# A change to a kernel

A Trainium2 kernel in raw Bass. Each change is traced through the code before it is run; then its result is given, and at the end why.

## The inputs

The reference program's inputs, by name, type and shape:

~~~text
x: float32 [64, 128, 128]
ctx_512: float32 [64, 77, 64]
L0_attn_W_in: float32 [512, 128]
L0_attn_b_in: float32 [512]
L0_attn_W_x: float32 [40, 256]
L0_attn_b_x: float32 [40]
L0_attn_W_dt: float32 [256, 8]
L0_attn_b_dt: float32 [256]
L0_attn_A_log: float32 [256, 16]
L0_attn_D: float32 [256]
L0_attn_W_out: float32 [128, 256]
L0_attn_b_out: float32 [128]
L0_xattn_ln1_g: float32 [128]
L0_xattn_ln1_b: float32 [128]
L0_xattn_ln2_g: float32 [128]
L0_xattn_ln2_b: float32 [128]
L0_xattn_a1_wq: float32 [16, 128, 32]
L0_xattn_a1_wk: float32 [16, 128, 32]
L0_xattn_a1_wv: float32 [16, 128, 32]
L0_xattn_a1_li1_w: float32 [512, 128]
L0_xattn_a1_li1_b: float32 [128]
L0_xattn_a1_lnx_g: float32 [128]
L0_xattn_a1_lnx_b: float32 [128]
L0_xattn_a1_lny_g: float32 [128]
L0_xattn_a1_lny_b: float32 [128]
L0_xattn_a1_ln3_g: float32 [128]
L0_xattn_a1_ln3_b: float32 [128]
L0_xattn_a1_li2_w: float32 [128, 512]
L0_xattn_a1_li2_b: float32 [512]
L0_xattn_a1_li3_w: float32 [512, 128]
L0_xattn_a1_li3_b: float32 [128]
L0_xattn_a2_wq: float32 [16, 128, 32]
L0_xattn_a2_wk: float32 [16, 64, 32]
L0_xattn_a2_wv: float32 [16, 64, 32]
L0_xattn_a2_li1_w: float32 [512, 128]
L0_xattn_a2_li1_b: float32 [128]
L0_xattn_a2_lnx_g: float32 [128]
L0_xattn_a2_lnx_b: float32 [128]
L0_xattn_a2_lny_g: float32 [64]
L0_xattn_a2_lny_b: float32 [64]
L0_xattn_a2_ln3_g: float32 [128]
L0_xattn_a2_ln3_b: float32 [128]
L0_xattn_a2_li2_w: float32 [128, 512]
L0_xattn_a2_li2_b: float32 [512]
L0_xattn_a2_li3_w: float32 [512, 128]
L0_xattn_a2_li3_b: float32 [128]
L0_ffn_W_r: float32 [128, 128]
L0_ffn_W_k: float32 [128, 128]
L0_ffn_W_v: float32 [128, 128]
L0_ffn_mu_r: float32 [128]
L0_ffn_mu_k: float32 [128]
L1_attn_q1_w: float32 [128, 128]
L1_attn_k1_w: float32 [128, 128]
L1_attn_k2_w: float32 [128, 128]
L1_attn_gw_w: float32 [1, 8]
L1_attn_sw_w: float32 [1, 8]
L1_attn_c_proj_w: float32 [128, 128]
L1_xattn_Wq: float32 [128, 128]
L1_xattn_bq: float32 [128]
L1_xattn_Wk: float32 [64, 128]
L1_xattn_bk: float32 [128]
L1_xattn_Wv: float32 [64, 128]
L1_xattn_bv: float32 [128]
L1_xattn_Wo: float32 [128, 128]
L1_xattn_bo: float32 [128]
L1_ffn_centroids: float32 [8, 128]
L1_ffn_gamma: float32 [8, 128]
L1_ffn_beta: float32 [8, 128]
L1_ffn_W1: float32 [8, 512, 128]
L1_ffn_b1: float32 [8, 512]
L1_ffn_W2: float32 [8, 128, 512]
L1_ffn_b2: float32 [8, 128]
~~~

## The kernel

This version passes the check below. Parts that the changes do not touch are left out, as marked.

~~~python
from contextlib import ExitStack
import numpy as np
import concourse.bass as bass
from concourse import mybir
F32 = mybir.dt.float32
BF16 = mybir.dt.bfloat16
ALU = mybir.AluOpType
ACT = mybir.ActivationFunctionType
AX = mybir.AxisListType
T = 128
C = 128
P = 128
GROUP = 4
GT = GROUP * T
EPS = 1e-5
def needed(count):
    return not (isinstance(count, int) and count <= 0)
# ... lines 18 to 35 left out
    def bank(self, name):
        return self.stack.enter_context(self.nc.psum_tensor(f"{self.name}_{name}", [P, 512], F32))
# ... lines 38 to 48 left out
class Weights:
# ... lines 50 to 62 left out
    def view(self, tile, name):
        at, (rows, cols) = self.at[name]
        return tile[0:rows, at : at + cols]
# ... lines 66 to 80 left out
def ssm_phase(nc, env, name, wd, w):
# ... lines 82 to 85 left out
    with Phase(nc, name) as ph:
        wt = ph.sb("wt", [P, w.n])
        V = lambda k: w.view(wt, k)
        ident, w_in, b_in, w_x, b_x, w_dt, b_dt, a_log, d_skip, w_out, bor, pick = (V(k) for k in (
            "ident", "w_in", "b_in", "w_x", "b_x", "w_dt", "b_dt", "a_log", "d_skip", "w_out", "bor", "pick"))
# ... lines 91 to 135 left out
        def lagged(g, p, lag, slot):
            i = g * N + (p - lag)
            if isinstance(i, int) and not 0 <= i < NG * N:
                return None
            return i, (p - lag) % N, slot if p >= lag else 1 - slot
        def first(g):
# ... lines 142 to 167 left out
        def _(pe):
# ... lines 169 to 190 left out
            def step(g, slot, rng, more):
                for p in rng:
# ... lines 193 to 212 left out
                    if p == 2 and not first(g):
# ... lines 214 to 223 left out
        def _(act):
            act.wait_ge(loaded, 16)
            act.activation(nega[:, :], a_log, ACT.Exp).then_inc(setup, 1)
            def head(g, slot, p):
# ... lines 228 to 251 left out
                if p == 12:
# ... lines 253 to 255 left out
                    act.activation(spl[:, :, :], spl[:, :, :], ACT.Exp, scale=-1.0).then_inc(dt_ready, 1)
                    act.wait_ge(dt_ready, g * DT + 2)
                    act.activation(spl[:, :, :], spl[:, :, :], ACT.Ln, bias=1.0).then_inc(dt_ready, 1)
            def step(g, slot, rng, more):
                for p in rng:
                    if now := lagged(g, p, 0, slot):
# ... lines 262 to 270 left out
                        for half in range(2):
                            o = act.activation(
                                dA[:, n % 2, half * GT:(half + 1) * GT].rearrange("p (b t) -> p b t", b=GROUP)[:, :, 1:T],
                                by_batch(delta[:, s, half, :])[:, :, 1:T], ACT.Exp,
# ... lines 275 to 281 left out
        def _(dve):
            dve.wait_ge(loaded, 16)
            dve.tensor_copy(spread[:, :, :], bcast(pick, 2, P)).then_inc(setup, 1)
# ... lines 285 to 295 left out
            def step(g, slot, rng, more):
                for p in rng:
                    if p == 1 and not first(g):
# ... lines 299 to 320 left out
                    if p == 3 and not first(g):
# ... lines 322 to 326 left out
                    if p == 4 and not first(g):
# ... lines 328 to 334 left out
        def _(pool):
# ... lines 336 to 351 left out
                    pool.wait_ge(split, at + 2)
                    pool.sem_inc(mark, 1)
                    for q in (32, 64):
                        o = pool.tensor_copy(parts[q:q + 32, slot, :], rest[q:q + 32, :])
                    o.then_inc(split, 1)
                    pool.wait_ge(split, at + 3)
                    pool.tensor_tensor(rest[64:96, :], rest[64:96, :], parts[64:96, slot, :], ALU.subtract)\
                        .then_inc(split, 1)
                    pool.wait_ge(split, at + 4)
                    pool.sem_inc(mark, 1)
                    pool.tensor_copy(parts[64:96, slot, :], rest[64:96, :]).then_inc(split, 1)
                    pool.wait_ge(split, at + 5)
                if p == 14:
                    pool.wait_ge(dt_ready, (g + 1) * DT)
                    pool.tensor_tensor(dx[:, slot], delta[:, slot], xi[:, slot], ALU.mult).then_inc(dx_ready, 1)
            def step(g, slot, rng, more):
                for p in rng:
                    if now := lagged(g, p, 0, slot):
                        i, n, s = now
                        if n == 0:
                            pool.wait_ge(dx_ready, g + 1)
                        pool.wait_ge(Bs_ready, i + 1)
                        if needed(i - 1):
                            pool.wait_ge(h_ready, i - 1)
                        pool.tensor_tensor(dBx[:, n % 2, :].rearrange("p (a t) -> p a t", a=2), dx[:, s],
                                           bcast(Bs[:, n % 2, :], 1, 2), ALU.mult).then_inc(dBx_ready, 1)
                    if p == 1 and not first(g):
                        pool.tensor_tensor(xr[:, :, :], X[:, bass.ds((g - 1) * GROUP, GROUP), :], by_batch(bor), ALU.add)\
                            .then_inc(xr_ready, 1)
                    if p == 3 and not first(g):
                        pool.wait_ge(vec, g * VEC)
                        pool.sem_inc(mark, 1)
                        inv_std(pool, power[:, :], mv[:, :, :], rstd[:, :], pool_step, (g - 1) * 2)
                    if more:
                        head(g + 1, 1 - slot, p)
            run(pool, head, step)
def wide_attention_phase(nc, env, name, wd, w, kind):
    X, XB, XC, NG = env["X"], env["XB"], env["XC"], env["NG"]
    own = kind == "self"
    D = 32
    HD = 16 * D
    TK = T if own else env["S"]
    CK = C if own else env["CTX"]
    NT = HD // P
    N = NG * GROUP
    SCALE = float(D) ** -0.5
    with Phase(nc, name) as ph:
        wt = ph.sb("wt", [P, w.n])
        V = lambda k: w.view(wt, k)
        ident, wq, wk, wv, wo, bor, gx, bx, gy, by, sel = (V(k) for k in (
            "ident", "wq", "wk", "wv", "wo", "bor", "gx", "bx", "gy", "by", "sel"))
        bias_q, bias_k, bias_v = ph.sb("bias_q", [P, NT]), ph.sb("bias_k", [P, NT]), ph.sb("bias_v", [P, HD])
        pick = ph.sb("pick", [P, 4, P], BF16)
        ident16 = ph.sb("ident16", [P, P], BF16)
        ones = ph.sb("ones", [P, 32])
        xin = ph.sb("xin", [P, GROUP, C])
        xT = ph.sb("xT", [P, GT])
        qT = ph.sb("qT", [P, 2, NT, GT])
        kT = ph.sb("kT", [P, 2, NT, GROUP * TK])
        v = ph.sb("v", [P, 2, GROUP, HD])
        x1b = ph.sb("x1b", [P, 2, GROUP, C])
        stats = ph.sb("stats", [P, 2, GROUP, 6])
        mv = ph.sb("mv", [P, 2, GROUP, 2])
        rstd = ph.sb("rstd", [P, 2, GROUP])
        power = ph.sb("power", [P, GROUP])
        if own:
            y = ph.sb("y", [P, GROUP, C])
            pm = ph.sb("pm", [P, 4, GT])
        else:
            ctx_t = ph.sb("ctx_t", [P, 2, GROUP, CK])
            cT = ph.sb("cT", [P, GROUP * TK])
        nmax = ph.sb("nmax", [P, 4, 4])
        nsplit = ph.sb("nsplit", [P, 4, 32], BF16)
        nmT = ph.sb("nmT", [P, 2, T], BF16)
# ... lines 426 to 433 stand in the diff
        (loaded, bias_mm, folded, power_set, s1_mm, max_ready, split_ready, turn_mm, nmT_ready, s2_mm, exp_ready,
         mask_ready, sum_mm, ln_ready, rinv_ready, pv_mm, oT_ready, out_mm, out_read, vec, pool_step, x1_normed,
         x1_ready, xin_ready, x1b_ready, proj_mm, by_act, by_dve, xc_ready) = (ph.sem(k) for k in (
             "loaded", "bias_mm", "folded", "power_set", "s1_mm", "max_ready", "split_ready", "turn_mm",
             "nmT_ready", "s2_mm", "exp_ready", "mask_ready", "sum_mm", "ln_ready", "rinv_ready", "pv_mm",
             "oT_ready", "out_mm", "out_read", "vec", "pool_step", "x1_normed", "x1_ready", "xin_ready",
             "x1b_ready", "proj_mm", "by_act", "by_dve", "xc_ready"))
        ctx_in = [ph.sem(f"ctx_in{i}") for i in range(2)]
        mark = ph.sem("mark")
        block = ph.block()
        FOLDED = 10
        jobs = [("x", 0, "act")] + ([] if own else [("c", 0, "act")])
        jobs += [("q", j, "act") for j in range(NT)] + [("k", j, "act") for j in range(NT)]
        jobs += [("v", b, "dve") for b in range(GROUP)]
        NJ = len(jobs)
        FIRST = NJ - 3 * NT
        N_ACT = sum(e == "act" for *_, e in jobs)
        N_DVE = NJ - N_ACT
        VEC = 4 * GROUP
        POOL = 5 if own else 4
        def place(n):
            what, i, _ = jobs[n]
            if what == "x":
                return (2, 0) if own else (1, 1)
            if what == "c":
                return (1, 1)
            at = n - FIRST
            order = [(2, 1)] * 4 + [(3, 0)] * 4 + [(3, 1)] * 4 if own else \
                [(2, 0)] * 3 + [(2, 1)] * 3 + [(3, 0)] * 3 + [(3, 1)] * 3
            return order[at]
        def emptied(n, g):
            what, _, e = jobs[n]
            k = sum(x == e for *_, x in jobs[:n]) + 1
            return (by_act, g * N_ACT + k) if e == "act" else (by_dve, g * N_DVE + k)
        def bank_free(n, g):
            if n >= 2:
                return emptied(n - 2, g)
            last = NJ - 1 if (NJ - 1) % 2 == n else NJ - 2
            return emptied(last, g - 1)
        def run(eng, head, step):
            head(0, 0, None, None)
            step(0, 0, range(GROUP), NG > 1)
            if NG > 2:
                with eng.Fori(1, NG - 2, 2) as g:
                    step(g, 1, range(GROUP), True)
                    step(g + 1, 0, range(GROUP), True)
            if NG > 1:
                step(NG - 1, (NG - 1) % 2, range(GROUP), False)
            step(NG, NG % 2, range(GROUP), False)
        def lagged(g, p, lag, slot):
            n = g * GROUP + (p - lag)
            if isinstance(n, int) and not 0 <= n < N:
                return None
            return n, (g if p >= lag else g - 1), (p - lag) % GROUP, slot if p >= lag else 1 - slot
        @block.sync
        def _(sp):
            sp.dma_start(wt[:, :], wd).then_inc(loaded, 16)
            if not own:
                def fetch(g, slot):
                    if needed((g - 1) * NJ):
                        sp.wait_ge(proj_mm, (g - 1) * NJ)
                    sp.dma_start(ctx_t[0:TK, slot], env["ctx"][:, bass.ds(g * GROUP, GROUP), :]).then_inc(ctx_in[slot], 16)
                fetch(0, 0)
                fetch(1, 1)
                if NG > 2:
                    with sp.Fori(2, NG - 1, 2) as g:
                        fetch(g, 0)
                        fetch(g + 1, 1)
        @block.tensor
        def _(pe):
            pe.wait_ge(loaded, 16)
            for j in range(NT):
                pe.matmul(pj[0][:, j:j + 1], wq[:, j * P:(j + 1) * P], bx)
                pe.matmul(pj[0][:, NT + j:NT + j + 1], wk[:, j * P:(j + 1) * P], by)
            pe.matmul(pj[1][:, 0:HD], V("by128"), wv).then_inc(bias_mm, 1)
            pe.wait_ge(folded, FOLDED)
            def job(g, slot, n):
                what, i, _ = jobs[n]
                bank = pj[n % 2]
                free, count = bank_free(n, g)
                if needed(count):
                    pe.wait_ge(free, count)
                if what == "x":
                    pe.wait_ge(xin_ready, g + 1 if own else 2 * g + 1)
                    for b in range(GROUP):
                        mm = pe.transpose(bank[:, b * T:(b + 1) * T], xin[:, b, :], ident)
                elif what == "c":
                    pe.wait_ge(xin_ready, 2 * g + 2)
                    pe.sem_inc(mark, 1)
                    for b in range(GROUP):
                        mm = pe.transpose(bank[0:CK, b * TK:(b + 1) * TK], ctx_t[0:TK, slot, b, :], ident[0:TK, 0:TK])
                elif what == "q":
                    if i == 0:
                        pe.wait_ge(*emptied(0, g))
                    mm = pe.matmul(bank[:, :], wq[:, i * P:(i + 1) * P], xT[:, :])
                elif what == "k":
                    if i == 0 and not own:
                        pe.wait_ge(*emptied(1, g))
                    src = xT[:, :] if own else cT[0:CK, :]
                    mm = pe.matmul(bank[:, 0:GROUP * TK], wk[0:CK, i * P:(i + 1) * P], src)
                else:
                    src = xT[:, i * T:(i + 1) * T] if own else cT[0:CK, i * TK:(i + 1) * TK]
                    mm = pe.matmul(bank[0:TK, 0:HD], src, wv[0:CK, :])
                mm.then_inc(proj_mm, 1)
            def head(g, slot, p, at):
# ... lines 539 to 560 stand in the diff
                for p in rng:
                    if now := lagged(g, p, 0, slot):
                        n, _, b, s = now
                        if b == 0:
# ... lines 565 to 577 stand in the diff
                        if needed(n - 2):
                            pe.wait_ge(ln_ready, n - 2)
                        pe.matmul(sb[:, 0:T], nsplit[:, :, :].rearrange("p r c -> p (r c)"), ident16[:, :])\
                            .then_inc(turn_mm, 1)
                    if now := lagged(g, p, 4, slot):
                        n, _, b, s = now
                        pe.wait_ge(oT_ready, n + 1)
                        for j in range(NT):
                            mm = pe.matmul(ob[:, 0:C], oT[:, j, :], wo[:, j * C:(j + 1) * C],
                                           start=(j == 0), stop=(j == NT - 1))
# ... lines 588 to 601 stand in the diff
                        n, gv, b, s = now
                        pe.wait_ge(exp_ready, 4 * n + 4)
                        if ahead := lagged(g, p, 1, slot):
                            pe.wait_ge(nmT_ready, ahead[0] + 1)
                        if needed(n):
                            pe.wait_ge(ln_ready, n)
                        for r in range(4):
                            mm = pe.matmul(sb[32 * r:32 * r + 32, :], ones[0:TK, :], pT[0:TK, b % 2, r, :])
                        mm.then_inc(sum_mm, 1)
                        if b == 0:
                            pe.wait_ge(by_dve, (gv + 1) * N_DVE)
                        if own:
                            pe.wait_ge(mask_ready, 4 * n + 4)
                        if needed(n):
                            pe.wait_ge(out_read, n)
                        for j in range(NT):
                            for r in range(4):
                                hd = j * P + 32 * r
                                mm = pe.matmul(ob[32 * r:32 * r + 32, j * T:(j + 1) * T], v[0:TK, s, b, hd:hd + 32],
                                               (pm[0:TK, r] if own else pT[0:TK, b % 2, r])[:, j * T:(j + 1) * T])
                        mm.then_inc(pv_mm, 1)
            run(pe, head, step)
        @block.scalar
        def _(act):
            act.preload_act_table_set("natural_log_exp_and_others")
            act.wait_ge(loaded, 16)
            act.wait_ge(folded, FOLDED)
            def empty(g, slot, n):
                what, i, e = jobs[n]
                if e != "act":
                    return
                bank = pj[n % 2]
                act.wait_ge(proj_mm, g * NJ + n + 1)
                if what == "x":
                    op = act.activation(xT[:, :], bank[:, :], ACT.Identity)
# ... lines 637 to 644 stand in the diff
                op.then_inc(by_act, 1)
            def head(g, slot, p, at):
# ... lines 647 to 674 stand in the diff
                        n, _, b, s = now
                        act.wait_ge(sum_mm, n + 1)
                        if needed(n):
                            act.wait_ge(oT_ready, n)
                        act.activation(rinv[:, :], sb[:, :], ACT.Ln).then_inc(ln_ready, 1)
                        act.wait_ge(ln_ready, n + 1)
                        act.activation(rinv[:, :], rinv[:, :], ACT.Exp, scale=-1.0).then_inc(rinv_ready, 1)
            run(act, head, step)
        @block.vector
        def _(dve):
            dve.wait_ge(loaded, 16)
            dve.tensor_copy(pick[:, :, :], bcast(sel, 2, P)).then_inc(folded, 1)
            dve.tensor_copy(ident16[:, :], ident).then_inc(folded, 1)
            dve.memset(ones[:, :], 1.0).then_inc(folded, 1)
            dve.memset(nsplit[:, :, :], 0.0).then_inc(folded, 1)
            dve.wait_ge(bias_mm, 1)
            dve.tensor_scalar(bias_q[:, :], pj[0][:, 0:NT], SCALE, None, ALU.mult).then_inc(folded, 1)
            dve.tensor_copy(bias_k[:, :], pj[0][:, NT:2 * NT]).then_inc(folded, 1)
            dve.tensor_copy(bias_v[:, :], pj[1][:, 0:HD]).then_inc(folded, 1)
            dve.tensor_scalar(wq, wq, gx, None, ALU.mult).then_inc(folded, 1)
            dve.tensor_scalar(wk, wk, gy, None, ALU.mult).then_inc(folded, 1)
            dve.tensor_scalar(wv, wv, gy, None, ALU.mult).then_inc(folded, 1)
            dve.wait_ge(folded, FOLDED)
            def empty(g, slot, n):
                what, i, e = jobs[n]
                if e != "dve":
                    return
                dve.wait_ge(proj_mm, g * NJ + n + 1)
                if i == 0 and needed((g - 1) * GROUP):
                    dve.wait_ge(pv_mm, (g - 1) * GROUP)
                dve.tensor_tensor(v[0:TK, slot, i, :], pj[n % 2][0:TK, 0:HD], bias_v[0:TK, :], ALU.add)\
                   .then_inc(by_dve, 1)
            def norms(g, slot, k):
                at = lambda b: g * GROUP + b
                if own and k == 0:
                    row_stats(dve, lambda b: X[:, at(b), :], stats[:, 0], mv[:, 0], vec, g * VEC, mark)
                if own and k == 1:
                    dve.wait_ge(pool_step, g * POOL + 2)
                    if needed(g):
                        dve.wait_ge(x1_ready, g)
                    normalise(dve, lambda b: y[:, b, :], lambda b: X[:, at(b), :], mv[:, 0], rstd[:, 0])\
                        .then_inc(x1_normed, 1)
                if own and k == 2:
                    dve.wait_ge(x1_ready, g + 1)
                    row_stats(dve, lambda b: XC[:, at(b), :], stats[:, 1], mv[:, 1], vec, g * VEC + 2 * GROUP, mark)
                if own and k == 3:
                    dve.wait_ge(pool_step, g * POOL + 5)
                    if needed((g - 1) * NJ + 1):
                        dve.wait_ge(proj_mm, (g - 1) * NJ + 1)
                    normalise(dve, lambda b: xin[:, b, :], lambda b: XC[:, at(b), :], mv[:, 1], rstd[:, 1])\
                        .then_inc(xin_ready, 1)
                if not own and k == 0:
                    row_stats(dve, lambda b: XC[:, at(b), :], stats[:, 0], mv[:, 0], vec, g * VEC, mark)
                    dve.wait_ge(ctx_in[slot], 8 * (g - slot) + 16)
                    row_stats(dve, lambda b: ctx_t[0:TK, slot, b, :], stats[0:TK, 1], mv[0:TK, 1], vec,
                              g * VEC + 2 * GROUP, mark)
                if not own and k == 2:
                    dve.wait_ge(pool_step, g * POOL + 4)
                    if needed((g - 1) * NJ + 1):
                        dve.wait_ge(proj_mm, (g - 1) * NJ + 1)
                    normalise(dve, lambda b: xin[:, b, :], lambda b: XC[:, at(b), :], mv[:, 0], rstd[:, 0])\
                        .then_inc(xin_ready, 1)
                    normalise(dve, lambda b: ctx_t[0:TK, slot, b, :], lambda b: ctx_t[0:TK, slot, b, :],
                              mv[0:TK, 1], rstd[0:TK, 1])\
                        .then_inc(xin_ready, 1)
            def head(g, slot, p, at):
                if p is None:
                    for k in range(4):
                        norms(g, slot, k)
                else:
                    if p < 2 and at == 0:
                        norms(g, slot, 2 * p)
                    if p == 0 and at == 1:
                        norms(g, slot, 1)
# ... lines 749 to 758 stand in the diff
                    if now := lagged(g, p, 4, slot):
                        n, _, b, s = now
                        dve.wait_ge(pv_mm, n + 1)
                        dve.wait_ge(rinv_ready, n + 1)
                        if needed(n):
                            dve.wait_ge(out_mm, n)
                        dve.tensor_tensor(oT[:, :, :].rearrange("p j t -> p (j t)"), ob[:, :], rinv[:, :], ALU.mult)\
                            .then_inc(oT_ready, 1)
                    if own and p == 2 and more:
                        norms(g + 1, 1 - slot, 3)
                    if now := lagged(g, p, 0, slot):
# ... lines 770 to 776 stand in the diff
                        dve.wait_ge(x1b_ready, gv + 1)
                        dve.tensor_tensor(XB[:, n, :], ob[:, 0:C], x1b[:, s, b, :], ALU.add).then_inc(out_read, 1)
                    if more:
# ... lines 780 to 786 stand in the diff
                        dve.tensor_copy(nsplit[:, :, 0:4], nmax[:, :, :]).then_inc(split_ready, 1)
                        dve.wait_ge(split_ready, 2 * n + 1)
                        dve.tensor_tensor(nsplit[:, :, 4:8], nmax[:, :, :], nsplit[:, :, 0:4], ALU.subtract)\
                            .then_inc(split_ready, 1)
                    if more:
                        head(g + 1, 1 - slot, p, 1)
            run(dve, head, step)
        @block.gpsimd
        def _(pool):
            pool.memset(power[:, :], -0.5).then_inc(power_set, 1)
            pool.wait_ge(loaded, 16)
            pool.wait_ge(power_set, 1)
            def norms(g, slot, k):
                gb = bass.ds(g * GROUP, GROUP)
                if own and k == 0:
                    pool.wait_ge(vec, g * VEC + 2 * GROUP)
                    pool.sem_inc(mark, 1)
                    inv_std(pool, power[:, :], mv[:, 0], rstd[:, 0], pool_step, g * POOL)
                if own and k == 1:
                    pool.wait_ge(x1_normed, g + 1)
                    pool.tensor_tensor(y[:, :, :], y[:, :, :], by_batch(V("g1r")), ALU.mult).then_inc(pool_step, 1)
                    pool.wait_ge(pool_step, g * POOL + 3)
                    pool.sem_inc(mark, 1)
                    pool.tensor_tensor(XC[:, gb, :], y[:, :, :], by_batch(V("be1r")), ALU.add).then_inc(x1_ready, 1)
                if own and k == 2:
                    pool.wait_ge(vec, (g + 1) * VEC)
                    pool.sem_inc(mark, 1)
                    inv_std(pool, power[:, :], mv[:, 1], rstd[:, 1], pool_step, g * POOL + 3)
                if not own and k == 0:
                    pool.wait_ge(vec, g * VEC + 2 * GROUP)
                    pool.sem_inc(mark, 1)
                    inv_std(pool, power[:, :], mv[:, 0], rstd[:, 0], pool_step, g * POOL)
                    pool.wait_ge(vec, (g + 1) * VEC)
                    pool.sem_inc(mark, 1)
                    inv_std(pool, power[0:TK, :], mv[0:TK, 1], rstd[0:TK, 1], pool_step, g * POOL + 2)
            def head(g, slot, p, at):
                if p is None:
                    for k in range(4):
                        norms(g, slot, k)
                elif p == 0:
                    norms(g, slot, at)
                elif p == 1 and at == 0:
                    norms(g, slot, 2)
            def masked(n, b, pair):
                if pair == 0 and needed(n):
                    pool.wait_ge(pv_mm, n)
                for i in range(2):
                    r = 2 * pair + i
                    pool.wait_ge(exp_ready, 4 * n + r + 1)
                    pool.tensor_tensor(pm[:, r, :].rearrange("p (h t) -> p h t", h=4),
                                       pT[:, b % 2, r, :].rearrange("p (h t) -> p h t", h=4),
                                       bcast(V("mask"), 1, 4), ALU.mult).then_inc(mask_ready, 1)
            def step(g, slot, rng, more):
                for p in rng:
                    if p == 0 and not (isinstance(g, int) and g >= NG):
                        if own:
                            pool.wait_ge(x1_ready, g + 1)
                        if needed((g - 1) * GROUP):
                            pool.wait_ge(out_read, (g - 1) * GROUP)
                        pool.sem_inc(mark, 1)
                        pool.tensor_tensor(x1b[:, slot], XC[:, bass.ds(g * GROUP, GROUP), :], by_batch(bor), ALU.add)\
                            .then_inc(x1b_ready, 1)
                    if own and (now := lagged(g, p, 2, slot)):
                        n, _, b, s = now
                        masked(n, b, 0)
                    if more:
                        head(g + 1, 1 - slot, p, 0)
                    if now := lagged(g, p, 4, slot):
                        n, gv, b, s = now
                        pool.wait_ge(out_read, n + 1)
                        pool.tensor_tensor(XC[:, n, :], XC[:, n, :], XB[:, n, :], ALU.add).then_inc(xc_ready, 1)
                    if own and (now := lagged(g, p, 2, slot)):
                        n, _, b, s = now
                        masked(n, b, 1)
# ... lines 861 to 863 left out
def attention_phase(nc, env, name, wd, w, kind):
# ... lines 865 to 869 left out
    TK = T if own else env["S"]
    CK = C if own else env["CTX"]
    NT = HD // P
    SCALE = float(D) ** -0.5
    with Phase(nc, name) as ph:
        wt = ph.sb("wt", [P, w.n])
        V = lambda k: w.view(wt, k)
# ... lines 877 to 884 left out
        qT = ph.sb("qT", [P, 2, NT, GT])
        kT = ph.sb("kT", [P, 2, NT, GROUP * TK])
# ... lines 887 to 897 left out
        nmax = ph.sb("nmax", [P, 2, 4])
        probs = ph.sb("probs", [P, 4, 4, TK])
        pT = ph.sb("pT", [P, 2, 4, T])
# ... lines 901 to 905 left out
        sp_ = [ph.bank(f"scores{i}") for i in range(2)]
# ... lines 907 to 910 left out
        (loaded, bias_mm, folded, power_set, scores_mm, max_ready, exp_ready, probs_turned, pT_ready,
         pv_mm, rsum_ready, o_ready, o_turned, oT_ready, out_mm, out_read, vec, pool_step, x1_normed, x1_ready, xin_ready, x1b_ready,
         proj_mm, by_act, by_dve, km_ready, xc_ready, x_out) = (ph.sem(k) for k in (
             "loaded", "bias_mm", "folded", "power_set", "scores_mm", "max_ready", "exp_ready",
# ... lines 915 to 956 left out
        def lagged(g, p, lag, slot):
            q = g * QUADS + (p - lag)
            if isinstance(q, int) and not 0 <= q < NG * QUADS:
                return None
            return q, g * GROUP + (p - lag) // 4, (p - lag) % QUADS, slot if p >= lag else 1 - slot
# ... lines 962 to 982 left out
        def _(pe):
# ... lines 984 to 990 left out
            def job(g, slot, n):
# ... lines 992 to 1001 left out
                elif what == "c":
# ... lines 1003 to 1006 left out
                elif what == "q":
# ... lines 1008 to 1010 left out
                elif what == "k":
# ... lines 1012 to 1026 left out
            def step(g, slot, rng, more):
                for p in rng:
                    if now := lagged(g, p, 0, slot):
# ... lines 1030 to 1034 left out
                        if needed(q - 1):
                            pe.wait_ge(exp_ready, q - 1)
                        if narrow:
                            if r == 0:
                                pe.wait_ge(km_ready, n + 1)
                            mm = pe.matmul(sp_[at % 2][:, 0:4 * TK], qT[:, s, 0, b * T:(b + 1) * T],
                                           km[:, b % 2, 4 * r:4 * r + 4, :])
                        else:
                            rows = slice(32 * r, 32 * r + 32)
                            for j in range(4):
                                mm = pe.matmul(sp_[at % 2][:, j * TK:(j + 1) * TK],
                                               qT[rows, s, j, b * T:(b + 1) * T],
                                               kT[rows, s, j, b * TK:(b + 1) * TK])
                        mm.then_inc(scores_mm, 1)
                    if now := lagged(g, p, 2, slot):
                        q, n, at, s = now
                        pe.wait_ge(exp_ready, q + 1)
# ... lines 1052 to 1056 left out
                    if now := lagged(g, p, 3, slot):
# ... lines 1058 to 1063 left out
                        for j in range(4):
                            hd = head_of(r, j) * D
                            mm = pe.matmul(op_[:, hd:hd + D], pT[0:TK, at % 2, j, :], v[0:TK, s, b, hd:hd + D])
# ... lines 1067 to 1086 left out
        def _(act):
            act.wait_ge(loaded, 16)
            act.wait_ge(folded, 1 if narrow else 6)
            def empty(g, slot, n):
# ... lines 1091 to 1097 left out
                elif what == "c":
                    op = act.activation(cT[0:CK, 0, :], bank[0:CK, 0:GROUP * TK], ACT.Identity)
                elif what == "q":
                    op = act.activation(qT[:, slot, i, :], bank[:, :], ACT.Identity, bias=bias_q[:, i:i + 1], scale=SCALE)
                else:
                    op = act.activation(kT[:, slot, i, :], bank[:, 0:GROUP * TK], ACT.Identity, bias=bias_k[:, i:i + 1])
# ... lines 1104 to 1108 left out
            def step(g, slot, rng, more):
                for p in rng:
                    if now := lagged(g, p, 0, slot):
                        q, n, at, s = now
                        b, r = at // 4, at % 4
                        act.wait_ge(max_ready, q + 1)
                        if needed(q - 3):
                            act.wait_ge(probs_turned, q - 3)
                        for j in range(4):
                            h = head_of(r, j)
                            op = act.activation(probs[:, at % 4, j, :], sp_[at % 2][:, j * TK:(j + 1) * TK], ACT.Exp,
                                                bias=nmax[:, at % 2, j:j + 1], accum_out=sums[:, b % 2, h:h + 1])
                        op.then_inc(exp_ready, 1)
# ... lines 1122 to 1132 left out
        def _(dve):
# ... lines 1134 to 1190 left out
            def step(g, slot, rng, more):
                for p in rng:
                    if now := lagged(g, p, 0, slot):
                        q, n, at, s = now
                        dve.wait_ge(scores_mm, q + 1)
                        dve.tensor_reduce(nmax[:, at % 2, :], sp_[at % 2][:, 0:4 * TK].rearrange("p (h t) -> p h t", h=4),
                                          AX.X, ALU.max, negate=True).then_inc(max_ready, 1)
                    if now := lagged(g, p, 2, slot):
# ... lines 1199 to 1203 left out
                        if own:
                            op = dve.tensor_tensor(pT[0:TK, at % 2], src, bcast(V("mask"), 1, 4), ALU.mult)
                        else:
                            op = dve.tensor_copy(pT[0:TK, at % 2], src)
# ... lines 1208 to 1237 left out
        def _(pool):
# ... lines 1239 to 1276 left out
            def block_keys(n, slot, b):
                if needed(4 * (n - 1)):
                    pool.wait_ge(scores_mm, 4 * (n - 1))
                pool.tensor_tensor(km[:, b % 2], bcast(kT[:, slot, 0, b * TK:(b + 1) * TK], 1, H),
# ... lines 1281 to 1284 left out
            def step(g, slot, rng, more):
# ... lines 1286 to 1288 left out
                for p in rng:
                    if narrow and p % 4 == 1 and (now := lagged(g, p, 1, slot)):
# ... lines 1291 to 1294 left out
                        elif more:
# ... lines 1296 to 1308 left out
def mlp_phase(nc, env, name, wd, w, last):
    X, XB, XC, NG = env["X"], env["XB"], env["XC"], env["NG"]
    U = 2
    with Phase(nc, name) as ph:
        wt = ph.sb("wt", [P, w.n])
        V = lambda k: w.view(wt, k)
# ... lines 1315 to 1454 left out
def channel_mix_phase(nc, env, name, wd, w):
    X, NG = env["X"], env["NG"]
    U = 2
    with Phase(nc, name) as ph:
        wt = ph.sb("wt", [P, w.n])
        V = lambda k: w.view(wt, k)
# ... lines 1461 to 1581 left out
def linear_attention_phase(nc, env, name, wd, w):
# ... lines 1583 to 1587 left out
    with Phase(nc, name) as ph:
        wt = ph.sb("wt", [P, w.n])
        V = lambda k: w.view(wt, k)
# ... lines 1591 to 1594 left out
        qT = ph.sb("qT", [P, 2, GT])
        qs = ph.sb("qs", [P, GT])
        qmT = ph.sb("qmT", [P, 2, GT])
        kT = ph.sb("kT", [P, 2, GT])
# ... lines 1599 to 1618 left out
        s1 = [ph.bank(f"s1{i}") for i in range(2)]
        s2 = [ph.bank(f"s2{i}") for i in range(2)]
# ... lines 1621 to 1624 left out
        (loaded, power_set, xc_ready, proj_mm, by_act, by_dve, gate_mm, gate_dve, gate_act, cum_mm, vs_ready,
         zeroed, qh_ready, qmh_ready, s1_mm, a1_ready, s2_mm, a2_ready, o1_mm, o1_ready, e_ready, o2_mm, os_ready,
         os_turned, oT_ready, out_mm, out_read, vec, pool_step, x_out) = (ph.sem(n) for n in (
             "loaded", "power_set", "xc_ready", "proj_mm", "by_act", "by_dve", "gate_mm", "gate_dve", "gate_act",
             "cum_mm", "vs_ready", "zeroed", "qh_ready", "qmh_ready", "s1_mm", "a1_ready", "s2_mm", "a2_ready",
# ... lines 1630 to 1635 left out
        def lagged(g, p, lag, slot):
            q = g * QUADS + (p - lag)
            if isinstance(q, int) and not 0 <= q < NG * QUADS:
                return None
            return q, g * GROUP + (p - lag) // 4, (p - lag) % QUADS, slot if p >= lag else 1 - slot
# ... lines 1641 to 1655 left out
        def _(pe):
            pe.wait_ge(loaded, 16)
            def head(g, slot, p):
# ... lines 1659 to 1674 left out
                if p == 10:
                    pe.wait_ge(by_act, g * ACT_N + 7)
                    n = GROUP * H
                    for b in range(GROUP):
                        pe.matmul(pj[:, b * H:(b + 1) * H], xT[:, b * T:(b + 1) * T], gw)
                        mm = pe.matmul(pj[:, n + b * H:n + (b + 1) * H], kT[:, slot, b * T:(b + 1) * T], sw)
# ... lines 1681 to 1684 left out
            def step(g, slot, rng, more):
                for p in rng:
                    if now := lagged(g, p, 0, slot):
# ... lines 1688 to 1692 left out
                        pe.matmul(s1[at % 2][:, :], kT[:, s, b * T:(b + 1) * T], qh[:, b % 2, 4 * r:4 * r + 4, :])\
                            .then_inc(s1_mm, 1)
                    if now := lagged(g, p, LAG2, slot):
# ... lines 1696 to 1700 left out
                        pe.matmul(s2[at % 2][:, :], k2T[:, s, b * T:(b + 1) * T], qmh[:, b % 2, 4 * r:4 * r + 4, :])\
                            .then_inc(s2_mm, 1)
# ... lines 1703 to 1741 left out
        def _(act):
            act.wait_ge(loaded, 16)
            def head(g, slot, p):
# ... lines 1745 to 1750 left out
                if p == 2:
                    act.wait_ge(proj_mm, g * 4 + 2)
                    act.activation(kT[:, slot, :], pj[:, :], ACT.Identity).then_inc(by_act, 1)
                if p == 7:
                    act.wait_ge(by_dve, g * DVE_N + 1)
                    act.activation(k2a[:, :], k2a[:, :], ACT.Exp).then_inc(by_act, 1)
                    act.wait_ge(by_act, N + 3)
                    act.activation(k2a[:, :], k2a[:, :], ACT.Ln, bias=1.0).then_inc(by_act, 1)
                if p == 8:
                    act.wait_ge(by_act, N + 4)
                    if needed((g - 1) * QUADS):
                        act.wait_ge(s2_mm, (g - 1) * QUADS)
                    act.activation(k2T[:, slot, :], k2a[:, :], ACT.Exp, scale=-1.0).then_inc(by_act, 1)
                    act.wait_ge(proj_mm, g * 4 + 4)
                    act.activation(qT[:, slot, :], pj[:, :], ACT.Identity).then_inc(by_act, 1)
# ... lines 1766 to 1768 left out
                if p == 10:
                    act.wait_ge(gate_dve, g * GD + 2)
                    act.activation(ga[:, :, :], ga[:, :, :], ACT.Exp).then_inc(gate_act, 1)
# ... lines 1772 to 1774 left out
                    act.activation(ga[:, 1, :], ga[:, 1, :], ACT.Exp, scale=-1.0).then_inc(gate_act, 1)
                if p == 12:
                    act.wait_ge(gate_dve, g * GD + 5)
                    act.activation(gc[:, slot, :], gc[:, slot, :], ACT.Exp).then_inc(gate_act, 1)
# ... lines 1779 to 1790 left out
        def _(dve):
            dve.wait_ge(loaded, 16)
            def head(g, slot, p):
# ... lines 1794 to 1800 left out
                if p == 9:
                    dve.wait_ge(by_act, g * ACT_N + 7)
                    dve.scalar_tensor_tensor(qmT[:, slot, :], qT[:, slot, :], 1.0 / float(np.sqrt(D)), qs[:, :],
# ... lines 1804 to 1828 left out
            def step(g, slot, rng, more):
                for p in rng:
                    if now := lagged(g, p, 0, slot):
                        q, n, at, s = now
                        dve.wait_ge(s1_mm, q + 1)
                        if needed(q - 1):
                            dve.wait_ge(o1_mm, q - 1)
                        dve.tensor_tensor(a1[:, at % 2], s1[at % 2][:, :].rearrange("p (h t) -> p h t", h=4),
                                          bcast(tri, 1, 4), ALU.mult).then_inc(a1_ready, 1)
                    if now := lagged(g, p, LAG2, slot):
                        q, n, at, s = now
                        dve.wait_ge(s2_mm, q + 1)
                        if needed(q - 1):
                            dve.wait_ge(o2_mm, q - 1)
                        dve.tensor_tensor(a2[:, at % 2], s2[at % 2][:, :].rearrange("p (h t) -> p h t", h=4),
# ... lines 1844 to 1879 left out
        def _(pool):
# ... lines 1881 to 1885 left out
            def by_head(n, b, slot):
                if needed(4 * (n - 1)):
                    pool.wait_ge(s1_mm, 4 * (n - 1))
                pool.tensor_tensor(qh[:, b % 2], bcast(qT[:, slot, b * T:(b + 1) * T], 1, H), bcast(heads, 2, T),
                                   ALU.mult).then_inc(qh_ready, 1)
            def by_head2(n, b, slot):
                if needed(4 * (n - 1)):
                    pool.wait_ge(s2_mm, 4 * (n - 1))
# ... lines 1894 to 1904 left out
            def step(g, slot, rng, more):
# ... lines 1906 to 1908 left out
                for p in rng:
# ... lines 1910 to 1914 left out
                    if p % 4 == 1 and (now := lagged(g, p, 1, slot)):
# ... lines 1916 to 1919 left out
                        elif more:
# ... lines 1921 to 1929 left out
def experts_phase(nc, env, name, wd, w, out):
# ... lines 1931 to 1933 left out
    with Phase(nc, name) as ph:
        wt = ph.sb("wt", [P, w.n])
        V = lambda k: w.view(wt, k)
# ... lines 1937 to 2013 left out
        def _(pe):
# ... lines 2015 to 2051 left out
            def second(i, k):
# ... lines 2053 to 2063 left out
            def step(g, slot, more):
                pe.wait_ge(zT_ready, g + 1)
                for e in range(E):
# ... lines 2067 to 2076 left out
                    if e or not (isinstance(g, int) and g == 0):
                        second(i - 1, (e - 1) % E)
                    if more:
                        head_part(g + 1, 1 - slot, e)
            def tail(g, slot):
                second(g * E + E - 1, E - 1)
# ... lines 2083 to 2120 left out
        def _(dve):
# ... lines 2122 to 2186 left out
            def step(g, slot, more):
                for e in range(E):
# ... lines 2189 to 2200 left out
                    elif not (isinstance(g, int) and g == 0):
# ... lines 2202 to 2237 left out
def decoder_kernel(nc, dram, weights, NB, S, CTX, E, out, phases=PHASES):
# ... lines 2239 to 2268 left out
def rows(v, times=1):
# ... lines 2270 to 2273 left out
def lay_out_weights(i):
# ... lines 2275 to 2294 left out
    w.add("bor", rows(a("b_out"), GROUP))
    w.add("pick", (at[:96, None] % 32 == np.arange(32)[None, :]).astype(np.float32))
    for kind, k in (("self", "a1_"), ("cross", "a2_")):
# ... lines 2298 to 2305 left out
        w.add("bor", rows(a("li1_b"), GROUP))
# ... lines 2307 to 2312 left out
        if kind == "self":
            w.add("g1r", rows(f["L0_xattn_ln1_g"], GROUP))
            w.add("be1r", rows(f["L0_xattn_ln1_b"], GROUP))
# ... lines 2316 to 2321 left out
        m.add("b3r", rows(a("li3_b"), GROUP))
        m.add("g3", a("ln3_g")[:, None])
        m.add("be3", a("ln3_b")[:, None])
        if kind == "self":
            m.add("g2r", rows(f["L0_xattn_ln2_g"], GROUP))
            m.add("be2r", rows(f["L0_xattn_ln2_b"], GROUP))
# ... lines 2328 to 2362 left out
    w.add("bor", rows(a("bo"), GROUP))
    w.add("bq", a("bq")[:, None])
    w.add("bk", a("bk")[:, None])
    w.add("bvr", rows(a("bv")))
# ... lines 2367 to 2369 left out
    E, F, _ = a("W1").shape
# ... lines 2371 to 2378 left out
    w.add("rank", rows(np.arange(E, 0, -1).astype(np.float32)))
# ... lines 2380 to 2405 left out
~~~

## The check

Each version is built for the chip and then run in the instruction-level simulator with its race detector on. The run must end, and the outputs must be finite and agree with the reference within bounds. A version can fail by a data race, a semaphore race, a deadlock, NaN or inf, wrong values, a read of memory that it has not written, or a refusal by the build. The simulator fills memory that was never written with NaN and refuses most reads of bytes that still belong to an earlier tile.

## Change 1, to the kernel above

~~~diff
--- before.py
+++ after.py
@@ -426,8 +426,7 @@
         pT = ph.sb("pT", [P, 2, 4, GT])
         rinv = ph.sb("rinv", [P, GT])
         oT = ph.sb("oT", [P, NT, T])
-        s1 = [ph.bank(f"first{i}") for i in range(2)]
-        s2 = [ph.bank(f"second{i}") for i in range(2)]
+        sc = [ph.bank(f"scores{r}") for r in range(4)]
         ob = ph.bank("out")
         sb = ph.bank("sums")
         pj = [ph.bank(f"proj{i}") for i in range(2)]
@@ -539,22 +538,22 @@
                 for n in range(NJ):
                     if p is None or place(n) == (p, at):
                         job(g, slot, n)
-            def first_scores(n, b, s, pair):
+            def first_scores(n, b, s):
                 for j in range(NT):
-                    for i in range(2):
-                        rows = slice(32 * (2 * pair + i), 32 * (2 * pair + i) + 32)
-                        mm = pe.matmul(s1[i][:, j * TK:(j + 1) * TK], qT[rows, s, j, b * T:(b + 1) * T],
+                    for r in range(4):
+                        rows = slice(32 * r, 32 * r + 32)
+                        mm = pe.matmul(sc[r][:, j * TK:(j + 1) * TK], qT[rows, s, j, b * T:(b + 1) * T],
                                        kT[rows, s, j, b * TK:(b + 1) * TK])
                 mm.then_inc(s1_mm, 1)
-            def second_scores(n, b, s, pair):
+            def second_scores(n, b, s):
                 for j in range(NT):
-                    for i in range(2):
-                        rows = slice(32 * (2 * pair + i), 32 * (2 * pair + i) + 32)
-                        pe.matmul(s2[i][0:TK, j * T:(j + 1) * T], pick[rows, j, 0:TK], nmT[rows, b % 2, :],
+                    for r in range(4):
+                        rows = slice(32 * r, 32 * r + 32)
+                        pe.matmul(sc[r][0:TK, j * T:(j + 1) * T], pick[rows, j, 0:TK], nmT[rows, b % 2, :],
                                   start=True, stop=False)
-                    for i in range(2):
-                        rows = slice(32 * (2 * pair + i), 32 * (2 * pair + i) + 32)
-                        mm = pe.matmul(s2[i][0:TK, j * T:(j + 1) * T], kT[rows, s, j, b * TK:(b + 1) * TK],
+                    for r in range(4):
+                        rows = slice(32 * r, 32 * r + 32)
+                        mm = pe.matmul(sc[r][0:TK, j * T:(j + 1) * T], kT[rows, s, j, b * TK:(b + 1) * TK],
                                        qT[rows, s, j, b * T:(b + 1) * T], start=False, stop=True)
                 mm.then_inc(s2_mm, 1)
             def step(g, slot, rng, more):
@@ -565,13 +564,9 @@
                             pe.wait_ge(by_act, (g + 1) * N_ACT)
                         if needed(4 * n):
                             pe.wait_ge(max_ready, 4 * n)
-                        first_scores(n, b, s, 0)
-                    if now := lagged(g, p, 2, slot):
-                        n, _, b, s = now
-                        pe.wait_ge(nmT_ready, n + 1)
-                        if needed(4 * n):
-                            pe.wait_ge(exp_ready, 4 * n)
-                        second_scores(n, b, s, 0)
+                        if needed(4 * (n - 2)):
+                            pe.wait_ge(exp_ready, 4 * (n - 2))
+                        first_scores(n, b, s)
                     if now := lagged(g, p, 1, slot):
                         n, _, b, s = now
                         pe.wait_ge(split_ready, 2 * (n + 1))
@@ -588,14 +583,14 @@
                         mm.then_inc(out_mm, 1)
                     if more:
                         head(g + 1, 1 - slot, p, 0)
-                    if now := lagged(g, p, 0, slot):
-                        n, _, b, s = now
-                        pe.wait_ge(max_ready, 4 * n + 2)
-                        first_scores(n, b, s, 1)
                     if now := lagged(g, p, 2, slot):
                         n, _, b, s = now
-                        pe.wait_ge(exp_ready, 4 * n + 2)
-                        second_scores(n, b, s, 1)
+                        pe.wait_ge(nmT_ready, n + 1)
+                        if ahead := lagged(g, p, 0, slot):
+                            pe.wait_ge(max_ready, 4 * (ahead[0] + 1))
+                        elif needed(4 * n):
+                            pe.wait_ge(exp_ready, 4 * n)
+                        second_scores(n, b, s)
                     if more:
                         head(g + 1, 1 - slot, p, 1)
                     if now := lagged(g, p, 3, slot):
@@ -637,8 +632,8 @@
                 elif what == "c":
                     op = act.activation(cT[0:CK, :], bank[0:CK, 0:GROUP * TK], ACT.Identity)
                 elif what == "q":
-                    if i == 0 and needed((g - 1) * 2 * GROUP):
-                        act.wait_ge(s2_mm, (g - 1) * 2 * GROUP)
+                    if i == 0 and needed((g - 1) * GROUP):
+                        act.wait_ge(s2_mm, (g - 1) * GROUP)
                     op = act.activation(qT[:, slot, i, :], bank[:, :], ACT.Identity, bias=bias_q[:, i:i + 1], scale=SCALE)
                 else:
                     op = act.activation(kT[:, slot, i, :], bank[:, 0:GROUP * TK], ACT.Identity, bias=bias_k[:, i:i + 1])
@@ -647,28 +642,25 @@
                 for n in range(NJ):
                     if p is None or place(n) == (p, at):
                         empty(g, slot, n)
-            def probabilities(n, b, pair):
-                act.wait_ge(s2_mm, 2 * n + pair + 1)
+            def probabilities(n, b):
+                act.wait_ge(s2_mm, n + 1)
                 if needed(n - 1):
                     act.wait_ge(pv_mm, n - 1)
-                for i in range(2):
-                    act.activation(pT[0:TK, b % 2, 2 * pair + i, :], s2[i][0:TK, :], ACT.Exp).then_inc(exp_ready, 1)
+                for r in range(4):
+                    act.activation(pT[0:TK, b % 2, r, :], sc[r][0:TK, :], ACT.Exp).then_inc(exp_ready, 1)
             def step(g, slot, rng, more):
                 for p in rng:
-                    if now := lagged(g, p, 2, slot):
-                        n, _, b, s = now
-                        probabilities(n, b, 0)
                     if now := lagged(g, p, 1, slot):
                         n, _, b, s = now
                         act.wait_ge(turn_mm, n + 1)
-                        if needed(2 * (n - 1)):
-                            act.wait_ge(s2_mm, 2 * (n - 1))
+                        if needed(n - 1):
+                            act.wait_ge(s2_mm, n - 1)
                         act.activation(nmT[:, b % 2, :], sb[:, 0:T], ACT.Copy).then_inc(nmT_ready, 1)
                     if more:
                         head(g + 1, 1 - slot, p, 0)
                     if now := lagged(g, p, 2, slot):
                         n, _, b, s = now
-                        probabilities(n, b, 1)
+                        probabilities(n, b)
                     if more:
                         head(g + 1, 1 - slot, p, 1)
                     if now := lagged(g, p, 3, slot):
@@ -749,10 +741,10 @@
                 for n in range(NJ):
                     if p is None or place(n) == (p, at):
                         empty(g, slot, n)
-            def maxima(n, pair):
-                dve.wait_ge(s1_mm, 2 * n + pair + 1)
-                for i in range(2):
-                    dve.tensor_reduce(nmax[:, 2 * pair + i, :], s1[i][:, 0:4 * TK].rearrange("p (h t) -> p h t", h=4),
+            def maxima(n):
+                dve.wait_ge(s1_mm, n + 1)
+                for r in range(4):
+                    dve.tensor_reduce(nmax[:, r, :], sc[r][:, 0:4 * TK].rearrange("p (h t) -> p h t", h=4),
                                       AX.X, ALU.max, negate=True).then_inc(max_ready, 1)
             def step(g, slot, rng, more):
                 for p in rng:
@@ -770,7 +762,7 @@
                         n, _, b, s = now
                         if needed(2 * n):
                             dve.wait_ge(split_ready, 2 * n)
-                        maxima(n, 0)
+                        maxima(n)
                     if now := lagged(g, p, 4, slot):
                         n, gv, b, s = now
                         dve.wait_ge(out_mm, n + 1)
@@ -780,7 +772,6 @@
                         head(g + 1, 1 - slot, p, 0)
                     if now := lagged(g, p, 0, slot):
                         n, _, b, s = now
-                        maxima(n, 1)
                         dve.wait_ge(max_ready, 4 * n + 4)
                         if needed(n):
                             dve.wait_ge(turn_mm, n)
~~~

### Trace

1. Hunks in order.
 - Banks: `s1[0..1]`, `s2[0..1]` become `sc[0..3]`.
 - PE helpers: the pair argument goes; r runs 0..3 into `sc[r]`; one `s1_mm` and one `s2_mm` per n.
 - PE lag 0: one `first_scores`, with a new `exp_ready` wait of 4(n-2).
 - PE lag 2: one `second_scores` after `head(..., 0)`, waiting `nmT_ready` and either `max_ready` 4(ahead+1) or `exp_ready` 4n.
 - ACT q job: `s2_mm` target (g-1)*GROUP.
 - ACT: one `probabilities` after head 0; the `nmT` guard becomes `s2_mm` n-1.
 - DVE: `maxima(n)` covers four banks, before the lag 4 read of `ob` that feeds `XB`.

2. PSUM space and placement. Before: 2+2+`ob`+`sb`+2 `pj` = 8 banks. After: 4+1+1+2 = 8, the full eight. Each `sc` row is 512 fp32; `(j+1) * T` reaches 512 at j=3, and NT = 512/128 = 4. Only this phase's helpers used `s1`/`s2`, and all the printed uses are converted.

3. Row tiles. The Trainium skill (PSUM) says that two TensorE writes from different row tiles into one bank and quadrant collide. Does any `sc` bank see two row tiles? `first_scores` uses rows 32r..32r+31 with `sc[r]`; `second_scores` uses the same rows for `pick`, `nmT`, `kT` and `qT` with `sc[r]`. Bank r only ever sees row tile r, across n as well. No collision.

4. Accumulation flags. Within `sc[r]`, for j=0 the pick matmul starts and the `kT` matmul adds on the same columns; then j=1 starts, clearing the bank's bits. Column block 0 is already complete, and clearing touches bits, not data. The four r streams lie in four banks. The sums are kept.

5. Can `first_scores(n)` overwrite unread data? In PE order the contents of `sc` run first(n), second(n-2), first(n+1), second(n-1).
 - n=0: empty banks, no wait.
 - n=1: the last contents are first(0); `max_ready` 4 covers its four reductions.
 - n=2: the last contents are first(1); `max_ready` 8 holds, and `exp_ready` 0 is not needed.
 - n=3: the last contents are second(0); `if needed(4 * (n - 2))` gives `exp_ready` 4, exactly the four exponentials of n=0.
 - Middle, n=9: the last contents are second(6), whose exps end at 28 = 4(9-2). Closed.

6. Can `second_scores(m)` overwrite first(m+2) before the maxima? With ahead = m+2, the wait is 4(m+3): m=0 gives 12, the reductions of n=0,1,2. The exps of m-1 were waited for by first(m+2) as 4m. At the tail take N=8, g=2, p=0: m=6, ahead is None, and `exp_ready` is 24, the exps through 5. The maxima of 7 were waited for as 32 by second(5) at g=1, p=3. Then m=7 waits 28. In the dynamic loop ahead is always a tuple, since its index is no plain int. Closed.

7. DVE and ACT meeting in one `sc` bank. Maxima(n) run while first(n) is resident; first(n) began after exp(n-3) and second(n-2) starts after the maxima. ACT reads only after `act.wait_ge(s2_mm, n + 1)`. The readers never overlap.

8. Semaphore counts. `s1_mm` reaches n+1 after first(n), which `maxima` awaits. `s2_mm` reaches n+1 after second(n). The `nmT` write for n reuses n-2's half: `s2_mm` n-1 says second(n-2) is complete. For the q slot at g'=g+1, group g-1 ends at n=4g-1, so 4g = (g'-1)*GROUP is exact, and `kT` follows it on ACT. The increment sits on the last matmul of each helper, and the TensorE page of the Trainium skill states that matmuls complete in program order, so it covers all of them. No target still counts pairs. Each semaphore has a single incrementing engine.

9. `nmax` and `pT`. `maxima(n)` runs after `split_ready` 2n, so the split of n-1 has read `nmax`; the split of n waits 4n+4. `probabilities(n)` waits `pv_mm` n-1, so pv(n-2), in cross a user of that `pT` half, is finished; `sum_mm(n-2)` precedes it on PE, and the pool's masks of n-2 precede that pv by `mask_ready`.

10. Deadlock question: is there now a cycle through `max_ready` 4(ahead+1)? At iteration i, DVE reaches maxima(i) after oT(i-4), which needs pv(i-4) and rinv(i-4), both of iteration i-1. At p=2, self, it also does `norms(..., 3)`, needing pool's k=2 work of p=1 and `proj_mm` of an earlier group. first(i) needs exp(i-3), which ACT issues in iteration i-1 after second(i-3). So maxima(i) needs nothing from PE after first(i).

11. PE between first(i) and second(i-2): turn(i-1) needs the split of i-1; the output matmul needs oT(i-4), which precedes the maxima; head 0 jobs need empties. Self, p=3, jobs 5..8: ACT does `nmT(i-1)`, then head 0, before `probabilities`, so the empties come. Cross, p=2, jobs 2..4: job 4 waits for q0's empty, in ACT's head 0; the q wait needs second(4g-1), issued at p=1. Cross v0 at (3,0) is emptied by DVE later, and the first to await it is job 12, at (3,1). Self x at (2,0) needs `xin_ready`, issued by DVE before its maxima, and ACT empties it in head 0. No cycle.

12. Pool, self: `masked(i-2, 0)` now stalls until all of second(i-2) is done, and `norms` come after it. At p=0, DVE's k=1 awaits pool's k=0, which awaits exp(i-2), which needs maxima(i) and `nmT(i-1)`; both precede DVE's k=1. At p=1, x1_ready for DVE's k=2 comes from pool's k=1 after mask pair 1 and `out_read` i-3, which DVE gave before; that DVE head follows maxima. Pool's tail lines at 861 to 863 are left out; the printed waits already resolve. PE's pv(i-3) needs masks of iteration i-1.

13. `sb` sharing. turn(i-1) waits `ln_ready` i-3, covering sums(i-4); sums(i-3) waits `nmT_ready` i. With `nmT` ahead of `probabilities` on ACT, this only gets earlier. ACT's rinv work needs `oT_ready` i-3, given by DVE early in iteration i.

14. Weighing: no fault was found. The riskiest access is first(n) overwriting `sc[r]` while ACT may still exponentiate n-3; `pe.wait_ge(exp_ready, 4 * (n - 2))` closes it, and its mirror is closed by `max_ready` 4(ahead+1). The forecast is that this version passes, with small doubt for the unseen lines.

Verdict before the run: it passes the check (chance of passing: 93 in 100).

### Result

The version failed with a data race.

~~~text
PsumBankConflict: PSUM bank conflict (core 0): PE WRITE(self_sums) and the earlier Activation READ(self_sums) both use PSUM bank 5, partitions 0-31, and nothing orders them: the earlier instruction is Activation instruction #939 and engine PE is only synchronized with Activation instructions through #938.
Prior Instruction I-4595 : ACT Activation wait:S[self_turn_mm]>=1 out=[dt.bfloat16@self_nmT_set:[[256, 128], [1, 128]]] in=[dt.float32@self_sums_set:[[512, 128], [1, 128]], 0, 1, 0] func=ActivationFunctionType.Copy  update:S[self_nmT_ready]++1
Current Instruction I-3020 :  PE Matmult wait:S[self_split_ready]>=4 out=[dt.float32@self_sums_set:[[512, 128], [1, 128]]] in=[dt.bfloat16@self_ident16_set:[[128, 128], [1, 128]], dt.bfloat16@self_nsplit_set:[[128, 128], [1, 128]]] start_tensor_calc=True stop_tensor_calc=True tile_size=(128, 128) tile_position=(0, 0)  update:S[self_turn_mm]++1
~~~

## Trying a fix

The message pairs the `turn_mm` matmul of n=1 (`split_ready` >= 4), writing `sb`, with the earlier ACT copy of `sb` into `nmT` for n=0 (`turn_mm` >= 1), Activation #939; PE is synchronized only through #938. Before the change, `second_scores(n - 1)`, with its `nmT_ready` wait of n, came before turn(n) in the same iteration. The change moved it below. Now turn(1) has no such wait, and turn(2) knows only `nmT_ready` 1, from second(0), where 2 is needed. From turn(3) on, the preceding iteration's sums wait supplies n. `ln_ready` n-2 covers only the Ln reads, so step 13 missed this reader. A repair can supply `nmT_ready` n before turn(n); a wait there covers both fill iterations and keeps the new order.

~~~diff
--- before.py
+++ after.py
@@ -573,4 +573,6 @@
                         if needed(n - 2):
                             pe.wait_ge(ln_ready, n - 2)
+                        if needed(n):
+                            pe.wait_ge(nmT_ready, n)
                         pe.matmul(sb[:, 0:T], nsplit[:, :, :].rearrange("p r c -> p (r c)"), ident16[:, :])\
                             .then_inc(turn_mm, 1)
~~~

`nmT_ready` reaches n when the copy of n-1 completes, so turn(n) can no longer write `sb` during that read, at n=1 and n=2 alike. ACT issues that copy one iteration before turn(n), needing only turn(n-1) and second(n-3), both earlier on PE, so no cycle arises. No count or PSUM total changes. The other waits moved with `second_scores` were recounted and guard `sc` only; a second hidden fault is the small remaining risk. Chance of passing: 92 in 100.

The patched version passed the check.

The run confirms the cure of the race at n=1; the version was not run on a chip. Neither "turn(2) knows only `nmT_ready` 1" nor "both fill iterations" holds. `first_scores` of 3 precedes turn(2) and waits `exp_ready` 4, which ACT reaches after its `nmT` copy for n=1. Only n=1 was exposed. Nor is it right that "`ln_ready` n-2 covers only the Ln reads": from n=3, where that wait first exists, it counts the Ln of n-3, which ACT issues after its `nmT` copy of n-1, so it orders that copy before turn(n) too. Later the new wait repeats an order already there and gives up no part of the change.

## Why change 1 failed

The Trainium skill (PSUM) states that a TensorE write meeting a ScalarE read in one bank and quadrant is a hardware error with wrong reads, so each PE write to `sb` must be ordered after ACT's last read, by a wait that counts that read or something ordered after it. Before the change, the wait carried by the pair-0 `second_scores` gave it. `split_ready` comes from DVE and does not prove that ACT has read. A chip is exposed whenever the timing overlaps (not run).

The trace in hindsight. Step 13 went wrong. It visited `sb`, checked `ln_ready` i-3 against sums(i-4) and `nmT_ready` i against sums(i-3), then concluded "this only gets earlier". It never asked what separates turn(n) from ACT's copy of turn(n-1), although these are two users of the same bank. ACT reading earlier in its own queue is no wait on PE.

Running the first trips would have shown it. At iteration 2, PE does `first_scores` of 2, whose `exp_ready` 0 is not needed, then turn(1). No sums come before iteration 3, and `second_scores` of 0 waits for `nmT_ready` 1 only after turn(1). At iteration 3 the new `exp_ready` wait of `first_scores` already covers turn(2).

Step 1 recorded the block's move, yet no step listed the wait that had left the place above the turn. Step 11 listed what turn(i-1) needs only for deadlock. Step 8's "Each semaphore has a single incrementing engine" is too wide, since both `pe.sem_inc(mark, 1)` and `pool.sem_inc(mark, 1)` are printed, but no printed wait reads `mark` and it plays no part in this race. The counts 4(n-2), 4(ahead+1) and the `s2_mm` targets hold on recount, so step 14's "no fault was found" fails on `sb` alone.

To carry over. When a block is moved later on an engine's queue, list the waits it carried and check each instruction it used to precede, on the first trips too, before later-stage waits exist. For a shared PSUM bank, check every write against the previous reader on another engine.
